# A change to a kernel

A Trainium2 kernel in raw Bass. Each change is traced through the code before it is run; then its result is given, and at the end why.

## The inputs

From the reference program:

~~~python
kernel_name = 'mk_conv_preact_d1_conv_nchw768_fd60a1'
_drawn_inputs = setup_inputs
def setup_inputs(seed: int = 0):
    np.random.seed(seed)
    _w = jnp.asarray
    def _rec_inputs():
        import jax
        import jax.numpy as jnp
        _gk = jax.random.key(seed)
        x = -0.0001538 + 1 * jax.random.normal(jax.random.fold_in(_gk, 1), (8, 768, 32, 32), jnp.float32)
        return x
    x = _rec_inputs()
    def _L0_conv_setup():
        import jax, jax.numpy as jnp
        import numpy as np
        N_HEADS = 12
        D_EMBED = 768
        D_HEAD = D_EMBED // N_HEADS
        key = jax.random.key(seed)
        k1, k2, k3, k4, k5 = jax.random.split(key, 5)
        b, c, h, w = (8, D_EMBED, 32, 32)
        scale = 1.0 / np.sqrt(D_EMBED)
        return {'x': jax.random.normal(k1, (b, c, h, w), dtype=jnp.float32), 'in_proj_w': jax.random.normal(k2, (3 * D_EMBED, D_EMBED), dtype=jnp.float32) * scale, 'in_proj_b': jax.random.normal(k3, (3 * D_EMBED,), dtype=jnp.float32) * 0.02, 'out_proj_w': jax.random.normal(k4, (D_EMBED, D_EMBED), dtype=jnp.float32) * scale, 'out_proj_b': jax.random.normal(k5, (D_EMBED,), dtype=jnp.float32) * 0.02}
    _L0_conv_all = _L0_conv_setup()
    _L0_conv_in = {k: v for k, v in _L0_conv_all.items() if k in ('in_proj_w', 'in_proj_b', 'out_proj_w', 'out_proj_b', )}
    del _L0_conv_all
    return {
        "x": x,
        "L0_conv_in_proj_w": _L0_conv_in["in_proj_w"],
        "L0_conv_in_proj_b": _L0_conv_in["in_proj_b"],
        "L0_conv_out_proj_w": _L0_conv_in["out_proj_w"],
        "L0_conv_out_proj_b": _L0_conv_in["out_proj_b"],
    }
def setup_inputs(seed=0):
    import zlib
    import numpy as np
    out = dict(_drawn_inputs(seed))
    spreads = {}
    factors = {'L0_conv_in_proj_b': 2.841, 'L0_conv_out_proj_b': 2.783}
    for name, (base, spread) in spreads.items():
        noise = np.random.default_rng([zlib.crc32(name.encode()), seed]).standard_normal(out[name].shape)
        drawn = base * np.exp(spread * noise) if base else spread * noise
        out[name] = jnp.asarray(drawn.astype(out[name].dtype))
    for name, factor in factors.items():
        out[name] = (out[name] * factor).astype(out[name].dtype)
    return out
~~~

## The kernel

This version passes the check below.

~~~python
from contextlib import ExitStack
import concourse.bass as bass
from concourse import mybir
F32 = mybir.dt.float32
F32R = mybir.dt.float32r
ALU = mybir.AluOpType
ACT = mybir.ActivationFunctionType
AX_X = mybir.AxisListType.X
P = 128
HALF = 512
D = 64
GROUPS = 32
GN_EPS = 1e-5
SIDES = 4
V_BANK, TURN_BANKS = 1, (2, 3)
SCALE = 0.125
def side_plan(kind, CT):
    def whole(name, *indices):
        return [(name, i, 0, CT) for i in indices]
    def slots(name, i, first, end):
        return [(name, i, first, end)]
    def mix(a, b):
        return [x for k in range(max(len(a), len(b))) for x in a[k:k + 1] + b[k:k + 1]]
    def out(*indices):
        return [] if kind == "start" else whole("out", *indices)
    last, later, more = kind == "last", kind != "start", kind != "final"
    plan = [
        whole("t", 0) + slots("qk", 0, 0, 3),
        slots("qk", 0, 3, CT) + later * whole("den", 1) + last * whole("avg", 0),
        last * whole("avg", 1) + slots("qk", 1, 0, 3) + whole("max", 0),
        slots("qk", 1, 3, CT) + whole("max", 2),
        whole("max", 4, 6) + whole("t", 1) + whole("max", 1, 3),
        mix(out(0, 1, 2, 3), whole("max", 5, 7, 8, 9)),
        mix(out(4, 5, 6, 7), whole("max", 10, 11, 12, 13)),
        whole("max", 14) + out(8) + whole("max", 15) + out(9) + whole("turn", 0, 1) + out(10, 11),
        more * slots("qk", 0, 0, 4),
        more * slots("qk", 0, 4, CT) + whole("den", 0),
    ]
    if more:
        v = [[("v", i, j, j + 1) for j in range(CT)] for i in range(2)]
        plan += [
            slots("qk", 1, 0, 4) + whole("max", 0),
            slots("qk", 1, 4, CT) + whole("max", 2) + v[0][0:1] + whole("max", 4),
            mix(whole("max", 6, 1, 3, 5), v[0][1:4]),
            mix(whole("max", 7, 8, 9, 10), v[0][4:] + v[1][0:1]),
            mix(whole("max", 11, 12, 13, 14), v[1][1:3]),
            whole("max", 15) + v[1][3:5] + whole("turn", 0, 1) + v[1][5:],
        ]
    return plan + [[]] * (16 - len(plan))
def assign_banks(plan, CT):
    reading = {"qk": 3, "v": 1, "t": 1}
    banks, writing, free, at = {}, [False] * SIDES, [0] * SIDES, 0
    for g, step in enumerate(plan):
        for name, i, first, end in step:
            key = (name, i, g // 8 if name in ("qk", "max", "turn") else 0)
            if first == 0:
                bank = min((free[k], k) for k in range(SIDES) if not writing[k])[1]
                banks[key], writing[bank] = bank, True
            if end == CT:
                writing[banks[key]] = False
            if name != "avg":
                at += 1
                free[banks[key]] = at + reading.get(name, 0)
    if ("v", 1, 0) in banks:
        part = max(key[2] for key in banks)
        number = {banks["turn", k, part]: TURN_BANKS[k] for k in range(2)}
        number.setdefault(banks["v", 1, 0], V_BANK)
        others = set(range(SIDES)) - set(number.values())
        number.update(zip(sorted(set(range(SIDES)) - set(number)), sorted(others)))
        banks = {key: number[bank] for key, bank in banks.items()}
    return banks
def ended(step, CT):
    return [(name, i) for name, i, _, end in step if end == CT]
def conv_attention_kernel(nc, x, w_all, b_qkv, b_out, group_mean, out):
    B, C, S = x.shape
    CT = C // P
    PAIRS = C // P
    KT = S // P
    NH = S // HALF
    STEPS = 2 * KT
    LAG = 2
    UNIT = CT * P
    OUTS = CT * NH
    Y_RING = 4
    MAXES = KT * NH
    assert S == NH * HALF and NH == 2 and D * 2 == P
    w_hi_dram = nc.dram_tensor("w_hi_scratch", [PAIRS * 4, P, UNIT], F32, kind="Internal").ap()
    w_lo_dram = nc.dram_tensor("w_lo_scratch", [PAIRS * 4, P, UNIT], F32, kind="Internal").ap()
    x_dram = x.rearrange("b (p j) s -> b p j s", j=CT)
    out_dram = out.rearrange("b (p j) s -> b p j s", j=CT)
    PROLOGUE = [[("avg", k) for k in range(2)], [("qk", i) for i in range(2)], [("v", i) for i in range(2)],
                [("max", i) for i in range(MAXES)], [("turn", i) for i in range(2)]]
    PLANS = {kind: side_plan(kind, CT) for kind in ("start", "loop", "last", "first", "final")}
    PLANS["prologue"] = [[(name, i, 0, CT) for tiles in PROLOGUE for name, i in tiles]]
    BANKS = {kind: assign_banks(plan, CT) for kind, plan in PLANS.items()}
    USES = {kind: [list(banks.values()).count(bank) for bank in range(SIDES)] for kind, banks in BANKS.items()}
    OUT_ORDER = [i for step in PLANS["loop"] for name, i in ended(step, CT) if name == "out"]
    BANKS["epilogue"] = {("den", 1, 0): 0, **{("out", i, 0): (k + 1) % SIDES for k, i in enumerate(OUT_ORDER)}}
    class Sides:
        def __init__(self, kind, base):
            self.kind, self.base, self.at = kind, base, [0] * SIDES
        def next(self, name, i, part=0):
            bank = BANKS[self.kind][name, i, part if name in ("qk", "max", "turn") else 0]
            self.at[bank] += 1
            return bank, self.base[bank] + (self.at[bank] - 1)
    def sides_of(n, b, kind):
        if kind == "prologue":
            return Sides(kind, [0] * SIDES)
        if kind == "start":
            return Sides(kind, USES["prologue"])
        more = [USES["last"][k] - USES["loop"][k] for k in range(SIDES)]
        base = [USES["prologue"][k] + USES["start"][k] + (n - 1) * USES["loop"][k] + b * more[k] for k in range(SIDES)]
        if kind == "epilogue":
            base = [base[k] - USES["loop"][k] + USES["final"][k] for k in range(SIDES)]
        return Sides(kind, base)
    with ExitStack() as ctx:
        def sb(name, shape, dt=F32):
            return ctx.enter_context(nc.sbuf_tensor(name, shape, dt))
        def sem(name):
            return ctx.enter_context(nc.semaphore(name))
        y = sb("y", [P, CT, S])
        xs = sb("xs", [P, 2, S])
        xh = sb("xh", [P, CT, S], F32R)
        xl = sb("xl", [P, CT, S], F32R)
        wqk = [sb(f"wqk_{x}", [P, CT, P], F32R) for x in ("h", "l")]
        wv = [sb(f"wv_{x}", [P, CT, P], F32R) for x in ("h", "l")]
        wo = [sb(f"wo_{x}", [P, CT, P], F32R) for x in ("h", "l")]
        qa = sb("qa", [P, 2, S], F32R)
        ka = sb("ka", [P, 2, S], F32R)
        qb = sb("qb", [P, 2, S], F32R)
        kb = sb("kb", [P, 2, S], F32R)
        v_t = sb("v_t", [P, S])
        v = sb("v", [P, KT, 2, P], F32R)
        p_f = sb("p_f", [P, 2, S])
        p_h = sb("p_h", [P, 2, S], F32R)
        p_l = sb("p_l", [P, 2, S], F32R)
        sums = sb("sums", [P, 2, S])
        o_bot = sb("o_bot", [P, HALF])
        o_sum = sb("o_sum", [P, HALF])
        o_rcp = sb("o_rcp", [P, HALF])
        o_n = sb("o_n", [P, S])
        oh = sb("oh", [P, S], F32R)
        ol = sb("ol", [P, S], F32R)
        y_part = sb("y_part", [P, Y_RING, HALF])
        mx = sb("mx", [P, NH, KT])
        mx_row = sb("mx_row", [P, KT])
        ident = sb("ident", [P, P])
        ones = sb("ones", [P, D])
        bqk = sb("bqk", [P, 2])
        bv = sb("bv", [P, 1])
        bout = sb("bout", [P, CT])
        gmean = sb("gmean", [P, P])
        st = sb("st", [P, CT * NH, 6])
        mv = sb("mv", [P, 2])
        g_mean = sb("g_mean", [P, 1])
        g_diff = sb("g_diff", [P, 1])
        g_sq = sb("g_sq", [P, 1])
        g_var = sb("g_var", [P, 1])
        g_rstd = sb("g_rstd", [P, 1])
        minus_half = sb("minus_half", [P, 1])
        ps_s = ctx.enter_context(nc.psum_tensor("ps_s", [P, S], F32))
        ps_o = ctx.enter_context(nc.psum_tensor("ps_o", [P, S], F32))
        side = [ctx.enter_context(nc.psum_tensor(f"side{k}", [P, HALF], F32)) for k in range(SIDES)]
        consts_in = sem("consts_in")
        w_raw_in = [sem(f"w_raw_in{i}") for i in range(2)]
        w_split_out = [sem(f"w_split_out{i}") for i in range(2)]
        wqk_in = sem("wqk_in")
        wv_in = sem("wv_in")
        wo_in = sem("wo_in")
        y_in = sem("y_in")
        y_stored = sem("y_stored")
        xs_in = [sem(f"xs_in{i}") for i in range(2)]
        consts_set = sem("consts_set")
        w_hi_done = sem("w_hi_done")
        w_lo_done = sem("w_lo_done")
        side_ready = [sem(f"side_ready{k}") for k in range(SIDES)]
        side_free = [sem(f"side_free{k}") for k in range(SIDES)]
        stats_done = sem("stats_done")
        gn_step = sem("gn_step")
        gn_rstd = sem("gn_rstd")
        x_cent = sem("x_cent")
        x_hi = sem("x_hi")
        x_lo = sem("x_lo")
        qk_hi = sem("qk_hi")
        v_hi = sem("v_hi")
        max_done = sem("max_done")
        scores = sem("scores")
        p_done = sem("p_done")
        p_hi = sem("p_hi")
        p_lo = sem("p_lo")
        p_sum = sem("p_sum")
        pv = sem("pv")
        bot = sem("bot")
        o_added = sem("o_added")
        o_norm = sem("o_norm")
        o_hi = sem("o_hi")
        o_lo = sem("o_lo")
        y_added = sem("y_added")
        block = ctx.enter_context(nc.Block())
        def wait(eng, s, value):
            if not isinstance(value, int) or value > 0:
                eng.wait_ge(s, value)
        def loop(eng, body):
            body(0, 0, 0, "start")
            with eng.Fori(0, B - 1) as b:
                with eng.Fori(1, PAIRS - 1) as pr:
                    body(b * PAIRS + pr, pr, b, "loop")
                body(b * PAIRS + PAIRS - 1, PAIRS - 1, b, "last")
                body((b + 1) * PAIRS, 0, b + 1, "first")
            with eng.Fori(1, PAIRS - 1) as pr:
                body((B - 1) * PAIRS + pr, pr, B - 1, "loop")
            body(B * PAIRS - 1, PAIRS - 1, B - 1, "final")
        def next_pair(pair):
            return (pair + 1) % PAIRS if isinstance(pair, int) else pair + 1
        @block.sync
        def _(sp):
            def load_slot(b, j, ring, waits=()):
                src = x_dram[b, :, j, :]
                if not isinstance(b, int):
                    sp.lower_val(src.offset * 4)
                for _, value in waits:
                    if not isinstance(value, int):
                        sp.lower_val(value)
                for s, value in waits:
                    sp.wait_ge(s, value)
                sp.dma_start(xs[:, ring, :], src).then_inc(xs_in[ring], 16)
            def load_unit(tiles, done, pair, which, waits=(), bias=None):
                u = pair * 4 + which
                pairs = [(t[:].bitcast(F32), d[u].rearrange("p (j n) -> p j n", j=CT))
                         for t, d in zip(tiles, (w_hi_dram, w_lo_dram))]
                if bias is not None:
                    pairs.append((bias, b_qkv[pair * 3 + which]))
                if not isinstance(u, int):
                    for _, src in pairs:
                        sp.lower_val(src.offset * 4)
                for _, value in waits:
                    if not isinstance(value, int):
                        sp.lower_val(value)
                for s, value in waits:
                    sp.wait_ge(s, value)
                for dst, src in pairs:
                    sp.dma_start(dst, src).then_inc(done, 16)
            sp.dma_start(bout[:], b_out).then_inc(consts_in, 16)
            sp.dma_start(gmean[:], group_mean).then_inc(consts_in, 16)
            third = CT // 2
            raw = [y[:, third * i:third * (i + 1), :].rearrange("p j s -> p (j s)") for i in range(2)]
            split = [[t[:, third * i:third * (i + 1), :].rearrange("p j s -> p (j s)").bitcast(F32).rearrange(
                "p (u n) -> p u n", u=4) for i in range(2)] for t in (xh, xl)]
            for i in range(PAIRS + 1):
                if i < PAIRS:
                    if i >= 2:
                        sp.wait_ge(w_lo_done, i - 1)
                    sp.dma_start(raw[i % 2], w_all[i]).then_inc(w_raw_in[i % 2], 16)
                    if i >= 2:
                        sp.wait_ge(stats_done, i - 1)
                    load_slot(0, i, i % 2)
                if i >= 1:
                    k = i - 1
                    sp.wait_ge(w_lo_done, i)
                    for d, t in ((w_hi_dram, split[0]), (w_lo_dram, split[1])):
                        sp.dma_start(d[4 * k:4 * k + 4].rearrange("u p n -> p u n"), t[k % 2]).then_inc(w_split_out[k % 2], 16)
            for i in range(2):
                sp.wait_ge(w_split_out[i], 32 * (PAIRS // 2))
            load_unit(wqk, wqk_in, 0, 0, bias=bqk[:, 0:1])
            load_unit(wv, wv_in, 0, 2, bias=bv[:])
            load_unit(wo, wo_in, 0, 3)
            for j in range(CT):
                load_slot(0, j, j % 2, [(stats_done, CT) if j < 2 else (x_lo, j - 1)])
            sp.dma_start(y[:], x_dram[0]).then_inc(y_in, 16)
            load_unit(wqk, wqk_in, 0, 1, [(qk_hi, 3)], bqk[:, 1:2])
            def body(n, pair, b, kind):
                q = next_pair(pair)
                nxt = kind != "final"
                stats = kind in ("loop", "last") and not (isinstance(b, int) and b == B - 1)
                if stats:
                    if kind == "loop":
                        load_slot(b + 1, pair - 1, 0, [(x_lo, (b + 1) * CT), (stats_done, b * CT + pair + CT - 1)])
                    else:
                        load_slot(b + 1, CT - 2, 0, [(stats_done, (b + 1) * CT + CT - 2)])
                        load_slot(b + 1, CT - 1, 1)
                if nxt:
                    load_unit(wv, wv_in, q, 2, [(v_hi, 2 * n + 1)], bv[:])
                if kind == "last":
                    for j in range(2):
                        load_slot(b + 1, j, j, [(stats_done, (b + 2) * CT)])
                if nxt:
                    load_unit(wqk, wqk_in, q, 0, [(qk_hi, 8 * n + 7)], bqk[:, 0:1])
                if kind == "last":
                    for j in range(2, CT):
                        load_slot(b + 1, j, j % 2, [(x_lo, (b + 1) * CT + j - 1)])
                if kind == "first":
                    dst = out_dram[b - 1]
                    sp.lower_val(dst.offset * 4)
                    sp.wait_ge(y_added, n * OUTS)
                    sp.dma_start(dst, y[:]).then_inc(y_stored, 16)
                if kind != "start":
                    load_unit(wo, wo_in, pair, 3, [(y_added, n * OUTS)])
                if nxt:
                    load_unit(wqk, wqk_in, q, 1, [(qk_hi, 8 * n + 11)], bqk[:, 1:2])
                if kind == "first":
                    src = x_dram[b]
                    sp.lower_val(src.offset * 4)
                    sp.wait_ge(y_stored, b * 16)
                    sp.dma_start(y[:], src).then_inc(y_in, 16)
            loop(sp, body)
            sp.wait_ge(y_added, B * PAIRS * OUTS)
            sp.dma_start(out_dram[B - 1], y[:]).then_inc(y_stored, 16)
            sp.wait_ge(y_stored, 16 * B)
        @block.gpsimd
        def _(pool):
            nc.gpsimd.memset(ident[:], 0.0).then_inc(consts_set, 1)
            pool.wait_ge(consts_set, 1)
            nc.gpsimd.affine_select(out=ident[:], in_=ident[:], compare_op=ALU.not_equal, fill=1.0, base=0,
                                    pattern=[[-1, P]], channel_multiplier=1).then_inc(consts_set, 1)
            pool.wait_ge(consts_set, 2)
            nc.gpsimd.memset(ones[:], 1.0).then_inc(consts_set, 1)
            pool.wait_ge(consts_set, 3)
            nc.gpsimd.memset(minus_half[:], -0.5).then_inc(consts_set, 1)
            pool.wait_ge(consts_set, 4)
            nc.gpsimd.memset(kb[D:D + 1, :, :].bitcast(F32), 1.0).then_inc(consts_set, 1)
            pool.wait_ge(consts_set, 5)
            def read_side(sides, name, i, part, n, b):
                bank, used = sides.next(name, i, part)
                if name == "avg" and i == 1:
                    pool.wait_ge(side_free[bank], used + 1)
                    nc.gpsimd.tensor_tensor(g_rstd[:], g_var[:], minus_half[:], ALU.pow).then_inc(gn_rstd, 1)
                elif name == "out":
                    if i == OUT_ORDER[0]:
                        pool.wait_ge(y_in, 16 * (b + 1))
                    pool.wait_ge(side_free[bank], used + 1)
                    j, half = i // NH, slice((i % NH) * HALF, (i % NH + 1) * HALF)
                    nc.gpsimd.tensor_tensor(y[:, j, half], y[:, j, half], y_part[:, OUT_ORDER.index(i) % Y_RING, :],
                                            ALU.add).then_inc(y_added, 1)
            sides = sides_of(0, 0, "prologue")
            for tiles in PROLOGUE:
                for name, i in tiles:
                    read_side(sides, name, i, 0, 0, 0)
            def body(n, pair, b, kind):
                sides = sides_of(n, b, kind)
                for g, step in enumerate(PLANS[kind]):
                    h, t = g // KT, g % KT
                    if t >= 1:
                        pool.wait_ge(p_done, n * STEPS + g + 1)
                        if t == 1:
                            wait(pool, o_norm, 2 * n - 1 + h)
                        else:
                            pool.wait_ge(p_sum, (n * 2 + h) * (KT - 1) + t - 1)
                        first = p_f[:, (g - 1) % 2, :] if t == 1 else sums[:, h, :]
                        nc.gpsimd.tensor_tensor(sums[:, h, :], first, p_f[:, g % 2, :], ALU.add).then_inc(p_sum, 1)
                    for name, i in ended(step, CT):
                        read_side(sides, name, i, h, n - 1, b - 1 if kind == "first" else b)
            loop(pool, body)
            sides = sides_of(B * PAIRS, B - 1, "epilogue")
            sides.next("den", 1)
            for i in OUT_ORDER:
                read_side(sides, "out", i, 0, B * PAIRS - 1, B - 1)
        @block.scalar
        def _(act):
            act.wait_ge(consts_in, 32)
            third = CT // 2
            for i in range(PAIRS):
                act.wait_ge(w_raw_in[i % 2], 16 * (i // 2 + 1))
                if i >= 2:
                    act.wait_ge(w_split_out[i % 2], 32 * (i // 2))
                part = slice(third * (i % 2), third * (i % 2 + 1))
                nc.scalar.activation(xh[:, part, :], y[:, part, :], ACT.Copy).then_inc(w_hi_done, 1)
            for i in range(2):
                act.wait_ge(w_split_out[i], 32 * (PAIRS // 2))
            def normalise_hi(b, j):
                act.wait_ge(x_cent, b * CT + j + 1)
                nc.scalar.activation(xh[:, j, :], xs[:, j % 2, :], ACT.Copy).then_inc(x_hi, 1)
            def read_side(sides, name, i, part, n, h, last_part):
                bank, used = sides.next(name, i, part)
                ps, half = side[bank], slice(i * HALF, (i + 1) * HALF)
                if name == "qk":
                    act.wait_ge(side_ready[bank], used + 1)
                    bias = bqk[:, h:h + 1]
                    for rows, first, second in ((slice(0, D), qa[0:D], qa[D:P]), (slice(D, P), ka[0:D], kb[0:D])):
                        nc.scalar.activation(first[:, h, half], ps[rows, :], ACT.Identity, bias=bias[rows])
                        nc.scalar.activation(second[:, h, half], ps[rows, :], ACT.Identity, bias=bias[rows]).then_inc(qk_hi, 1)
                elif name == "v":
                    act.wait_ge(side_ready[bank], used + 1)
                    nc.scalar.activation(v_t[:, half], ps[:], ACT.Identity, bias=bv[:]).then_inc(side_free[bank], 1)
                elif name == "t":
                    act.wait_ge(side_ready[bank], used + 1)
                    nc.scalar.activation(v[:, 4 * i:4 * i + 4, :, 0:D], ps[:].rearrange("p (t h d) -> p t h d", t=4, h=2),
                                         ACT.Copy).then_inc(v_hi, 1)
                elif name == "turn":
                    act.wait_ge(side_ready[bank], used + 1)
                    nc.scalar.activation(qb[D:D + 1, h, half], ps[0:1, :], ACT.Copy, scale=-1.0).then_inc(side_free[bank], 1)
                elif name == "out":
                    order = OUT_ORDER.index(i)
                    if order >= Y_RING:
                        act.wait_ge(y_added, n * OUTS + order + 1 - Y_RING)
                    act.wait_ge(side_ready[bank], used + 1)
                    bias = bout[:, i // NH:i // NH + 1] if last_part else 0.0
                    nc.scalar.activation(y_part[:, order % Y_RING, :], ps[:], ACT.Identity, bias=bias).then_inc(side_free[bank], 1)
            def move_bottom(n, h):
                act.wait_ge(pv, n * STEPS + h * KT + KT)
                for i in range(NH):
                    last = nc.scalar.activation(o_bot[D * i:D * i + D, :], ps_o[D:P, i * HALF:(i + 1) * HALF], ACT.Copy)
                last.then_inc(bot, 1)
            def out_high(n):
                act.wait_ge(o_norm, 2 * n + 2)
                nc.scalar.activation(oh[:], o_n[:], ACT.Copy).then_inc(o_hi, 1)
            sides = sides_of(0, 0, "prologue")
            for tiles in PROLOGUE:
                for name, i in tiles:
                    read_side(sides, name, i, 0, 0, 0, False)
                if tiles[0][0] == "avg":
                    for j in range(CT):
                        normalise_hi(0, j)
            def body(n, pair, b, kind):
                sides = sides_of(n, b, kind)
                def read_step(g, step):
                    for name, i in ended(step, CT):
                        ahead = name == "v" or g >= KT
                        read_side(sides, name, i, g // KT, n - 1 if name == "out" else n, 0 if ahead else 1, kind == "first")
                for g, step in enumerate(PLANS[kind]):
                    act.wait_ge(scores, n * STEPS + g + 1)
                    wait(act, p_lo, n * STEPS + g - 1)
                    wait(act, p_sum, n * 2 * (KT - 1) + ((g - 2) // KT) * (KT - 1) + max((g - 2) % KT, 1))
                    nc.scalar.activation(p_f[:, g % 2, :], ps_s[:], ACT.Exp, scale=SCALE).then_inc(p_done, 1)
                    if g == 1 and kind != "start":
                        move_bottom(n - 1, 1)
                    if g == KT + 1:
                        move_bottom(n, 0)
                    wait(act, pv, n * STEPS + g - 1)
                    nc.scalar.activation(p_h[:, g % 2, :], ps_s[:], ACT.Exp, scale=SCALE).then_inc(p_hi, 1)
                    if g == 3 and kind != "start":
                        out_high(n - 1)
                    if kind == "last" and 3 <= g < 3 + CT:
                        normalise_hi(b + 1, g - 3)
                    read_step(g, step)
            loop(act, body)
            n = B * PAIRS
            sides = sides_of(n, B - 1, "epilogue")
            sides.next("den", 1)
            move_bottom(n - 1, 1)
            out_high(n - 1)
            for i in OUT_ORDER:
                read_side(sides, "out", i, 0, n - 1, 1, True)
        @block.vector
        def _(dve):
            def slot_statistics(b, j, ring, loads):
                dve.wait_ge(xs_in[ring], loads * 16)
                for i in range(NH):
                    c = j * NH + i
                    dst = st[:, c, :] if isinstance(c, int) else st[:, bass.ds(c, 1), :]
                    last = nc.vector.bn_stats(dst, xs[:, ring, i * HALF:(i + 1) * HALF])
                last.then_inc(stats_done, 1)
            def centre(b, j):
                if j == 0:
                    dve.wait_ge(gn_rstd, b + 1)
                if isinstance(b, int):
                    before = CT // 2
                else:
                    before = CT + (b - 1) * 8 + CT - 1 if j % 2 == 0 else CT + (b - 1) * 4 + 1
                dve.wait_ge(xs_in[j % 2], (before + j // 2 + 1) * 16)
                x_slot = xs[:, j % 2, :]
                nc.vector.tensor_scalar(x_slot, x_slot, g_mean[:], g_rstd[:], ALU.subtract, ALU.mult).then_inc(x_cent, 1)
            def normalise_lo(b, j):
                dve.wait_ge(x_hi, b * CT + j + 1)
                nc.vector.tensor_tensor(xl[:, j, :], xs[:, j % 2, :], xh[:, j, :].bitcast(F32), ALU.subtract).then_inc(x_lo, 1)
            def read_side(sides, name, i, part, n, h, b):
                bank, used = sides.next(name, i, part)
                ps, half = side[bank], slice(i * HALF, (i + 1) * HALF)
                if name == "qk":
                    tile = (2 * n + h) * NH + i
                    bias = bqk[:, h:h + 1]
                    dve.wait_ge(qk_hi, 2 * tile + 1)
                    nc.vector.scalar_tensor_tensor(qb[0:D, h, half], ps[0:D, :], bias[0:D], qa[0:D, h, half].bitcast(F32),
                                                   ALU.add, ALU.subtract)
                    dve.wait_ge(qk_hi, 2 * tile + 2)
                    nc.vector.scalar_tensor_tensor(ka[D:P, h, half], ps[D:P, :], bias[D:P], ka[0:D, h, half].bitcast(F32),
                                                   ALU.add, ALU.subtract).then_inc(side_free[bank], 1)
                elif name == "t":
                    dve.wait_ge(v_hi, n * NH + i + 1)
                    nc.vector.tensor_tensor(v[:, 4 * i:4 * i + 4, :, D:P], ps[:].rearrange("p (t h d) -> p t h d", t=4, h=2),
                                            v[:, 4 * i:4 * i + 4, :, 0:D].bitcast(F32), ALU.subtract).then_inc(side_free[bank], 1)
                elif name == "max":
                    dve.wait_ge(side_ready[bank], used + 1)
                    nc.vector.tensor_reduce(mx[:, i % NH, i // NH:i // NH + 1], ps[:], AX_X, ALU.max).then_inc(side_free[bank], 1)
                    if i == MAXES - 1:
                        dve.wait_ge(side_free[bank], used + 1)
                        nc.vector.tensor_tensor(mx_row[:], mx[:, 0, :], mx[:, 1, :], ALU.max).then_inc(max_done, 1)
                elif name == "den":
                    dve.wait_ge(side_ready[bank], used + 1)
                    nc.vector.reciprocal(o_rcp[:, 0:HALF // 2], ps[:, 0:HALF // 2])
                elif name == "avg":
                    dve.wait_ge(side_ready[bank], used + 1)
                    if i == 0:
                        nc.vector.tensor_copy(g_mean[:], ps[:, 0:1]).then_inc(side_free[bank], 1)
                        dve.wait_ge(side_free[bank], used + 1)
                        nc.vector.tensor_tensor(g_diff[:], mv[:, 0:1], g_mean[:], ALU.subtract).then_inc(gn_step, 1)
                        dve.wait_ge(gn_step, b * 3 + 2)
                        nc.vector.scalar_tensor_tensor(g_sq[:], g_diff[:], g_diff[:], mv[:, 1:2],
                                                       ALU.mult, ALU.add).then_inc(gn_step, 1)
                    else:
                        nc.vector.tensor_scalar(g_var[:], ps[:, 0:1], GN_EPS, None, ALU.add).then_inc(side_free[bank], 1)
                return bank, used + 1
            def probability_low(n, g):
                dve.wait_ge(p_hi, n * STEPS + g + 1)
                wait(dve, pv, n * STEPS + g - 1)
                nc.vector.tensor_tensor(p_l[:, g % 2, :], p_f[:, g % 2, :], p_h[:, g % 2, :].bitcast(F32),
                                        ALU.subtract).then_inc(p_lo, 1)
            def add_bottom(n, h):
                dve.wait_ge(bot, n * 2 + h + 1)
                for i in range(NH):
                    last = nc.vector.tensor_tensor(o_sum[D * i:D * i + D, :], ps_o[0:D, i * HALF:(i + 1) * HALF],
                                                   o_bot[D * i:D * i + D, :], ALU.add)
                last.then_inc(o_added, 1)
            def invert_rest(den):
                bank, _ = den
                nc.vector.reciprocal(o_rcp[:, HALF // 2:], side[bank][:, HALF // 2:]).then_inc(side_free[bank], 1)
            def normalise_out(n, h, inverted):
                dve.wait_ge(side_free[inverted[0]], inverted[1])
                dve.wait_ge(o_added, n * 2 + h + 1)
                for i in range(NH):
                    last = nc.vector.tensor_tensor(o_n[D * h:D * h + D, i * HALF:(i + 1) * HALF], o_sum[D * i:D * i + D, :],
                                                   o_rcp[D * i:D * i + D, :], ALU.mult)
                last.then_inc(o_norm, 1)
            def out_low(n):
                dve.wait_ge(o_hi, n + 1)
                nc.vector.tensor_tensor(ol[:], o_n[:], oh[:].bitcast(F32), ALU.subtract).then_inc(o_lo, 1)
            third = CT // 2
            for i in range(PAIRS):
                part = slice(third * (i % 2), third * (i % 2 + 1))
                dve.wait_ge(w_hi_done, i + 1)
                if i >= 2:
                    dve.wait_ge(w_split_out[i % 2], 32 * (i // 2))
                nc.vector.tensor_tensor(xl[:, part, :], y[:, part, :], xh[:, part, :].bitcast(F32),
                                        ALU.subtract).then_inc(w_lo_done, 1)
                slot_statistics(0, i, i % 2, i // 2 + 1)
            for i in range(2):
                dve.wait_ge(w_split_out[i], 32 * (PAIRS // 2))
            dve.wait_ge(stats_done, CT)
            nc.vector.bn_aggr(mv[:], st[:]).then_inc(gn_step, 1)
            sides = sides_of(0, 0, "prologue")
            for tiles in PROLOGUE:
                for name, i in tiles:
                    read_side(sides, name, i, 0, 0, 0, 0)
                if tiles[0][0] == "avg":
                    for j in range(CT):
                        centre(0, j)
                        normalise_lo(0, j)
            def body(n, pair, b, kind):
                sides = sides_of(n, b, kind)
                state = {}
                def read_step(g, step):
                    for name, i in ended(step, CT):
                        if g < KT:
                            free = read_side(sides, name, i, 0, n, 1, b + 1)
                        else:
                            free = read_side(sides, name, i, 1, n + 1, 0, b + 1)
                        if name == "den":
                            state["den"] = free
                stats = kind in ("loop", "last") and not (isinstance(b, int) and b == B - 1)
                for g, step in enumerate(PLANS[kind]):
                    if kind == "last" and g == 1:
                        dve.wait_ge(stats_done, (b + 2) * CT)
                    if g >= 1:
                        probability_low(n, g - 1)
                    elif kind != "start":
                        probability_low(n - 1, STEPS - 1)
                    if g == 2 and kind != "start":
                        invert_rest(state["den"])
                        normalise_out(n - 1, 1, state["den"])
                    if g == KT + 2:
                        invert_rest(state["den"])
                        normalise_out(n, 0, state["den"])
                    if g == 1 and kind != "start":
                        add_bottom(n - 1, 1)
                    if g == KT + 1:
                        add_bottom(n, 0)
                    if kind == "last" and g == 1:
                        nc.vector.bn_aggr(mv[:], st[:]).then_inc(gn_step, 1)
                    if kind == "last" and 3 <= g < 3 + CT:
                        centre(b + 1, g - 3)
                    read_step(g, step)
                    if g == 4 and kind != "start":
                        out_low(n - 1)
                    if kind == "last" and 3 <= g < 3 + CT:
                        normalise_lo(b + 1, g - 3)
                    if stats and kind == "loop" and g == KT:
                        slot_statistics(b + 1, pair - 1, 0, CT + b * 8 + pair)
                    if stats and kind == "last" and g == 0:
                        slot_statistics(b + 1, CT - 2, 0, CT + b * 8 + CT - 1)
                        slot_statistics(b + 1, CT - 1, 1, CT + b * 4 + 1)
            loop(dve, body)
            n = B * PAIRS
            sides = sides_of(n, B - 1, "epilogue")
            probability_low(n - 1, STEPS - 1)
            add_bottom(n - 1, 1)
            den = read_side(sides, "den", 1, 0, n, 1, 0)
            invert_rest(den)
            normalise_out(n - 1, 1, den)
            out_low(n - 1)
        @block.tensor
        def _(pe):
            pe.wait_ge(consts_set, 5)
            pe.wait_ge(consts_in, 32)
            ready, newest = {}, {}
            def write_side(sides, piece, part, n, h, b, fresh_x):
                name, i, first, end = piece
                if first == 0:
                    bank, used = sides.next(name, i, part)
                    wait(pe, side_free[bank], used)
                    ready[name, i] = bank, used + 1
                    newest[bank] = name, i
                bank = ready[name, i][0]
                ps, half = side[bank], slice(i * HALF, (i + 1) * HALF)
                if name in ("qk", "v"):
                    w = wqk if name == "qk" else wv
                    if first == 0 and i == 0:
                        if name == "qk":
                            pe.wait_ge(wqk_in, 48 * (2 * n + h + 1))
                        else:
                            pe.wait_ge(wv_in, 48 * (n + 1))
                    for j in range(first, end):
                        if fresh_x and name == "qk" and i == 0:
                            pe.wait_ge(x_lo, b * CT + j + 1)
                        for k, (ww, xx) in enumerate(((w[0], xh), (w[0], xl), (w[1], xh))):
                            last = nc.tensor.matmul(ps[:], ww[:, j, :], xx[:, j, half], start=(j == 0 and k == 0),
                                                    stop=(j == CT - 1 and k == 2))
                elif name == "t":
                    for t in range(4):
                        last = nc.tensor.transpose(ps[:, t * P:(t + 1) * P], v_t[:, (4 * i + t) * P:(4 * i + t + 1) * P], ident[:])
                elif name == "max":
                    wait_ready(("qk", max(i // NH // 4, i % NH)))
                    t, keys = i // NH, slice((i % NH) * HALF, (i % NH + 1) * HALF)
                    last = nc.tensor.matmul(ps[:], qa[:, h, t * P:(t + 1) * P], ka[:, h, keys], start=True, stop=True)
                elif name == "turn":
                    if i == 0:
                        pe.wait_ge(max_done, 2 * n + h + 1)
                    for t in range(4):
                        last = nc.tensor.transpose(ps[0:1, t * P:(t + 1) * P], mx_row[:, 4 * i + t:4 * i + t + 1], ident[:])
                elif name == "den":
                    pe.wait_ge(p_sum, (n * 2 + h + 1) * (KT - 1))
                    for k in range(NH):
                        last = nc.tensor.matmul(ps[D * k:D * k + D, :], ones[:], sums[:, h, k * HALF:(k + 1) * HALF],
                                                start=True, stop=True)
                elif name == "avg":
                    pe.wait_ge(gn_step, b * 3 + 1 + 2 * i)
                    last = nc.tensor.matmul(ps[:, 0:1], gmean[:], mv[:, 0:1] if i == 0 else g_sq[:], start=True, stop=True)
                elif name == "out":
                    if i == OUT_ORDER[0]:
                        pe.wait_ge(wo_in, 32 * (n + 1))
                        pe.wait_ge(o_lo, n + 1)
                    j, cols = i // NH, slice((i % NH) * HALF, (i % NH + 1) * HALF)
                    for k, (ww, oo) in enumerate(((wo[0], oh), (wo[0], ol), (wo[1], oh))):
                        last = nc.tensor.matmul(ps[:], ww[:, j, :], oo[:, cols], start=(k == 0), stop=(k == 2))
                if end == CT:
                    last.then_inc(side_ready[bank], 1)
            def wait_ready(*tiles):
                for tile in tiles:
                    bank, count = ready[tile]
                    if newest[bank] == tile:
                        pe.wait_ge(side_free[bank], count)
            def score_step(n, g):
                h, t = g // KT, g % KT
                wait(pe, p_hi, n * STEPS + g)
                keys = slice(t * P, (t + 1) * P)
                for kk, qq, rows in ((ka, qa, P), (kb, qb, D + 1)):
                    for i in range(NH):
                        last = nc.tensor.matmul(ps_s[:, i * HALF:(i + 1) * HALF], kk[0:rows, h, keys],
                                                qq[0:rows, h, i * HALF:(i + 1) * HALF],
                                                start=(rows == P), stop=(rows != P))
                last.then_inc(scores, 1)
            def value_step(n, g):
                h, t = g // KT, g % KT
                if g in (0, KT // 2):
                    wait_ready(("t", t // 4))
                if t == 0:
                    wait(pe, o_added, n * 2 + h)
                pe.wait_ge(p_hi, n * STEPS + g + 1)
                for k, pp in enumerate((p_h, p_l)):
                    if k == 1:
                        pe.wait_ge(p_lo, n * STEPS + g + 1)
                    for i in range(NH):
                        last = nc.tensor.matmul(ps_o[:, i * HALF:(i + 1) * HALF], v[:, t, h, :],
                                                pp[:, g % 2, i * HALF:(i + 1) * HALF],
                                                start=(t == 0 and k == 0), stop=(t == KT - 1 and k == 1))
                last.then_inc(pv, 1)
            sides = sides_of(0, 0, "prologue")
            for tiles in PROLOGUE:
                for name, i in tiles:
                    write_side(sides, (name, i, 0, CT), 0, 0, 0, 0, True)
            def body(n, pair, b, kind):
                sides = sides_of(n, b, kind)
                def write_step(g, step):
                    k = g // KT
                    for piece in step:
                        name = piece[0]
                        if name == "avg":
                            write_side(sides, piece, k, n, 0, b + 1, False)
                        elif name == "den":
                            write_side(sides, piece, k, n - piece[1], piece[1], b, False)
                        elif name == "out":
                            write_side(sides, piece, k, n - 1, 0, b, False)
                        elif k == 0:
                            write_side(sides, piece, k, n, 1, b, False)
                        else:
                            write_side(sides, piece, k, n + 1, 0, b + 1, kind == "last")
                for g, step in enumerate(PLANS[kind]):
                    if g == 0:
                        for bank in TURN_BANKS:
                            pe.wait_ge(side_free[bank], sides.base[bank])
                    if g == KT:
                        wait_ready(("turn", 0), ("turn", 1))
                    score_step(n, g)
                    if g >= LAG:
                        value_step(n, g - LAG)
                    elif kind != "start":
                        value_step(n - 1, STEPS + g - LAG)
                    if g == 0:
                        pe.wait_ge(side_free[V_BANK], sides.base[V_BANK])
                    write_step(g, step)
            loop(pe, body)
            n = B * PAIRS
            sides = sides_of(n, B - 1, "epilogue")
            for g in range(STEPS - LAG, STEPS):
                value_step(n - 1, g)
            write_side(sides, ("den", 1, 0, CT), 0, n - 1, 1, B - 1, False)
            for i in OUT_ORDER:
                write_side(sides, ("out", i, 0, CT), 0, n - 1, 0, B - 1, False)
def kernel(x, L0_conv_in_proj_w, L0_conv_in_proj_b, L0_conv_out_proj_w, L0_conv_out_proj_b):
    import numpy as np
    import concourse.bacc as bacc
    from concourse.bass_utils import run_bass_kernel_spmd
    x = np.asarray(x)
    B, C, H, W = x.shape
    S, CT, PAIRS = H * W, C // P, C // P
    w_in = np.asarray(L0_conv_in_proj_w).reshape(3, PAIRS, 2, D, P, CT)
    w_qk = w_in[0:2].transpose(1, 4, 2, 5, 0, 3)
    w_qk = w_qk.reshape(PAIRS, P, 2 * CT * P)
    w_v = w_in[2].transpose(0, 3, 4, 1, 2).reshape(PAIRS, P, CT * P)
    w_out = np.asarray(L0_conv_out_proj_w).reshape(P, CT, PAIRS, P)
    w_out = w_out.transpose(2, 3, 1, 0).reshape(PAIRS, P, CT * P)
    b_in = np.asarray(L0_conv_in_proj_b).reshape(3, PAIRS, 2, D)
    b_qk = b_in[0:2].transpose(1, 2, 0, 3).reshape(PAIRS, 2, P)
    b_v = b_in[2].reshape(PAIRS, 1, P)
    arrays = {
        "x_dram": np.ascontiguousarray(x.reshape(B, C, S)),
        "w_all_dram": np.ascontiguousarray(np.concatenate([w_qk, w_v, w_out], axis=2)),
        "b_qkv_dram": np.ascontiguousarray(np.concatenate([b_qk, b_v], axis=1).reshape(PAIRS * 3, P, 1)),
        "b_out_dram": np.ascontiguousarray(np.asarray(L0_conv_out_proj_b).reshape(P, CT)),
        "group_mean_dram": np.kron(np.eye(GROUPS), np.full((P // GROUPS, P // GROUPS), GROUPS / P)).astype(np.float32),
    }
    nc = bacc.Bacc("TRN2", target_bir_lowering=False, num_devices=1)
    args = [nc.dram_tensor(n, a.shape, mybir.dt.from_np(a.dtype), kind="ExternalInput").ap() for n, a in arrays.items()]
    out = nc.dram_tensor("out_dram", (B, C, S), F32, kind="ExternalOutput").ap()
    conv_attention_kernel(nc, *args, out)
    r = run_bass_kernel_spmd(nc, [arrays], core_ids=[0])
    return r.results[0]["out_dram"].reshape(B, C, H, W)
~~~

## The check

Each version is built for the chip and then run in the instruction-level simulator with its race detector on. The run must end, and the outputs must be finite and agree with the reference within bounds. A version can fail by a data race, a semaphore race, a deadlock, NaN or inf, wrong values, a read of memory that it has not written, or a refusal by the build. The simulator fills memory that was never written with NaN and refuses most reads of bytes that still belong to an earlier tile. The race detector takes semaphore waits and drains, with what follows from them, as order. Queue order serves between TensorE's matmuls and transposes, except in the row-tile case below; on another engine it does not order a compute instruction's write after an earlier compute instruction's read, whatever the distance. It also counts as data races, when nothing orders them, two engines on one PSUM bank and 32-partition quadrant, reads included; two matmuls from different row tiles of one tiling mode into one bank and quadrant; and two Pool instructions in which different Q7 cores both read or both write the same 16 partitions, the cores being counted from each operand's start partition. A wait on an engine's compute instruction covers its earlier compute instructions. Most reads of SBUF or PSUM bytes last written under another tensor's name are refused, padding included.

## Change 1, to the kernel above

~~~diff
--- before.py
+++ after.py
@@ -30,11 +30,11 @@
         last * whole("avg", 1) + slots("qk", 1, 0, 3) + whole("max", 0),
         slots("qk", 1, 3, CT) + whole("max", 2),
         whole("max", 4, 6) + whole("t", 1) + whole("max", 1, 3),
-        mix(out(0, 1, 2, 3), whole("max", 5, 7, 8, 9)),
-        mix(out(4, 5, 6, 7), whole("max", 10, 11, 12, 13)),
-        whole("max", 14) + out(8) + whole("max", 15) + out(9) + whole("turn", 0, 1) + out(10, 11),
-        more * slots("qk", 0, 0, 4),
-        more * slots("qk", 0, 4, CT) + whole("den", 0),
+        mix(whole("max", 5, 7, 8, 9), out(0, 1, 2)),
+        mix(whole("max", 10, 11, 12, 13), out(3, 4, 5)),
+        whole("max", 14, 15) + out(6, 7) + whole("turn", 0, 1) + out(8),
+        mix(more * slots("qk", 0, 0, 3), out(9, 10, 11)),
+        more * slots("qk", 0, 3, CT) + whole("den", 0),
     ]
     if more:
         v = [[("v", i, j, j + 1) for j in range(CT)] for i in range(2)]
@@ -319,11 +319,14 @@
             pool.wait_ge(consts_set, 4)
             nc.gpsimd.memset(kb[D:D + 1, :, :].bitcast(F32), 1.0).then_inc(consts_set, 1)
             pool.wait_ge(consts_set, 5)
+            inverted = []
             def read_side(sides, name, i, part, n, b):
                 bank, used = sides.next(name, i, part)
                 if name == "avg" and i == 1:
                     pool.wait_ge(side_free[bank], used + 1)
                     nc.gpsimd.tensor_tensor(g_rstd[:], g_var[:], minus_half[:], ALU.pow).then_inc(gn_rstd, 1)
+                elif name == "den":
+                    inverted.append((bank, used + 1))
                 elif name == "out":
                     if i == OUT_ORDER[0]:
                         pool.wait_ge(y_in, 16 * (b + 1))
@@ -331,6 +334,16 @@
                     j, half = i // NH, slice((i % NH) * HALF, (i % NH + 1) * HALF)
                     nc.gpsimd.tensor_tensor(y[:, j, half], y[:, j, half], y_part[:, OUT_ORDER.index(i) % Y_RING, :],
                                             ALU.add).then_inc(y_added, 1)
+            def normalise_out(n, h, inverted):
+                pool.wait_ge(side_free[inverted[0]], inverted[1])
+                pool.wait_ge(o_added, n * 2 + h + 1)
+                for i in range(NH):
+                    last = nc.gpsimd.tensor_tensor(o_n[D * h:D * h + D, i * HALF:(i + 1) * HALF], o_sum[D * i:D * i + D, :],
+                                                   o_rcp[D * i:D * i + D, :], ALU.mult)
+                last.then_inc(o_norm, 1)
+            def out_low(n):
+                pool.wait_ge(o_hi, n + 1)
+                nc.gpsimd.tensor_tensor(ol[:], o_n[:], oh[:].bitcast(F32), ALU.subtract).then_inc(o_lo, 1)
             sides = sides_of(0, 0, "prologue")
             for tiles in PROLOGUE:
                 for name, i in tiles:
@@ -347,11 +360,19 @@
                             pool.wait_ge(p_sum, (n * 2 + h) * (KT - 1) + t - 1)
                         first = p_f[:, (g - 1) % 2, :] if t == 1 else sums[:, h, :]
                         nc.gpsimd.tensor_tensor(sums[:, h, :], first, p_f[:, g % 2, :], ALU.add).then_inc(p_sum, 1)
+                    if g == 2 and kind != "start":
+                        normalise_out(n - 1, 1, inverted[-1])
+                    if g == 3 and kind != "start":
+                        out_low(n - 1)
+                    if g == KT + 2:
+                        normalise_out(n, 0, inverted[-1])
                     for name, i in ended(step, CT):
                         read_side(sides, name, i, h, n - 1, b - 1 if kind == "first" else b)
             loop(pool, body)
             sides = sides_of(B * PAIRS, B - 1, "epilogue")
-            sides.next("den", 1)
+            read_side(sides, "den", 1, 0, B * PAIRS - 1, B - 1)
+            normalise_out(B * PAIRS - 1, 1, inverted[-1])
+            out_low(B * PAIRS - 1)
             for i in OUT_ORDER:
                 read_side(sides, "out", i, 0, B * PAIRS - 1, B - 1)
         @block.scalar
@@ -513,16 +534,6 @@
             def invert_rest(den):
                 bank, _ = den
                 nc.vector.reciprocal(o_rcp[:, HALF // 2:], side[bank][:, HALF // 2:]).then_inc(side_free[bank], 1)
-            def normalise_out(n, h, inverted):
-                dve.wait_ge(side_free[inverted[0]], inverted[1])
-                dve.wait_ge(o_added, n * 2 + h + 1)
-                for i in range(NH):
-                    last = nc.vector.tensor_tensor(o_n[D * h:D * h + D, i * HALF:(i + 1) * HALF], o_sum[D * i:D * i + D, :],
-                                                   o_rcp[D * i:D * i + D, :], ALU.mult)
-                last.then_inc(o_norm, 1)
-            def out_low(n):
-                dve.wait_ge(o_hi, n + 1)
-                nc.vector.tensor_tensor(ol[:], o_n[:], oh[:].bitcast(F32), ALU.subtract).then_inc(o_lo, 1)
             third = CT // 2
             for i in range(PAIRS):
                 part = slice(third * (i % 2), third * (i % 2 + 1))
@@ -565,10 +576,8 @@
                         probability_low(n - 1, STEPS - 1)
                     if g == 2 and kind != "start":
                         invert_rest(state["den"])
-                        normalise_out(n - 1, 1, state["den"])
                     if g == KT + 2:
                         invert_rest(state["den"])
-                        normalise_out(n, 0, state["den"])
                     if g == 1 and kind != "start":
                         add_bottom(n - 1, 1)
                     if g == KT + 1:
@@ -578,8 +587,6 @@
                     if kind == "last" and 3 <= g < 3 + CT:
                         centre(b + 1, g - 3)
                     read_step(g, step)
-                    if g == 4 and kind != "start":
-                        out_low(n - 1)
                     if kind == "last" and 3 <= g < 3 + CT:
                         normalise_lo(b + 1, g - 3)
                     if stats and kind == "loop" and g == KT:
@@ -594,8 +601,6 @@
             add_bottom(n - 1, 1)
             den = read_side(sides, "den", 1, 0, n, 1, 0)
             invert_rest(den)
-            normalise_out(n - 1, 1, den)
-            out_low(n - 1)
         @block.tensor
         def _(pe):
             pe.wait_ge(consts_set, 5)
~~~

### Trace

1. Hunks in order.
- Plan: steps 5 to 9 are rearranged. Out tiles become 0-2 in g=5, 3-5 in g=6, 6-8 in g=7, 9-11 in g=8. The qk split becomes 0..3 and 3..6. This touches side banks, BANKS, USES, OUT_ORDER, y_added, wo_in, wo, y_part.
- Pool: list `inverted`; the "den" tile records (bank, used+1).
- Pool: new `normalise_out` (reads o_sum and o_rcp, writes o_n, increments o_norm) and `out_low` (reads o_n and oh, writes ol, increments o_lo).
- Pool body: calls at g=2, g=3, g=KT+2=10.
- Pool epilogue: den, normalise_out, out_low.
- Vector: both functions and their five calls are removed, with their waits on side_free, o_added and o_hi.

2. Constants: CT=6, KT=8, STEPS=16, OUTS=12, NH=2, D=64, Y_RING=4. OUT_ORDER is 0..11.

3. Do out tiles in g=8 create a wait cycle through SP? The weight loads of SP's body(n), kind "loop", run in order: wv load, wqk load 0 waiting `(qk_hi, 8 * n + 7)`, wo load waiting `(y_added, n * OUTS)`, wqk load 1 waiting 8n+11.
- Step 8 is mix([qk 0..3], out 9,10,11) = qk(0,0,3), out 9, out 10, out 11.
- TensorE at qk first==0, i==0, k=1 is called with n+1, h=0: `pe.wait_ge(wqk_in, 48 * (2 * n + h + 1))` = 48(2n+3).
- Loads: the prologue gives 48 and 96. Body 0 load 0 gives 144 = 48·3. So this qk needs only load 0 of body n, which SP issues before the y_added wait.
- qk_hi 8n+7 comes from head-1 qk tiles ending in g=1 and g=3. No cycle there.
- wqk load 1 follows the wo load and is needed at g=0 of body n+1, after all twelve outs. Closed by the position of `load_unit(wqk, wqk_in, q, 0` ahead of the wo load.

4. Kind "last": TensorE's qk with fresh_x waits on x_lo for j=0..2 at g=8. Vector produces j=g-3, so j=2 at g=5 and j=5 at g=8. The pieces 3..6 come at g=9. No later value is demanded than is produced by g=8.

5. Index arguments at g=8. TensorE: `name == "out"` gives n-1 whatever k is. ScalarE: `n - 1 if name == "out"`. Pool: `n - 1`. The bank key uses part 0 for "out". Vector does nothing for "out" beyond `sides.next`. Four banks suffice: one is held by qk and three stay selectable. The order of `next` per bank: TensorE calls it at first==0, the readers at end==CT. A bank marked `writing` takes no other tile in between, so counts agree.

6. `inverted[-1]` on Pool. den 1 ends in g=1 and is read after the step's other work, so it is present at g=2. den 0 ends in g=9 and is present at g=10, also for "start". The values are of the same body. Correct tile each time.

7. Operand legality. o_n, o_sum, o_rcp, oh and ol are SBUF, so the PSUM ban on GpSimd is not met. In `normalise_out` the output starts at partition 64h and the inputs at 64i, which differ for i≠h. Both inputs share a start. ol is float32r as a Pool output. Whether the builder accepts these two forms on Pool, the Trainium skill does not say; no verdict rests on it.

8. The two new neighbours on Pool. `for i in range(NH)` issues two multiplies with no wait between them.
- i=0 writes o_n[64h:64h+64, 0:512] and reads partitions 0..63.
- i=1 writes o_n[64h:64h+64, 512:1024] and reads partitions 64..127.
- Counting cores from each operand's start partition: both writes start at 64h, so the first 16 partitions go to core 0 in both. The reads cover disjoint partitions of o_sum and o_rcp. This pair is clean by itself.

9. The pair against other Pool instructions. Question: do different cores write the same 16 partitions, unordered?
- At g=2 Pool issues the sums add: writes sums[0:128], reads sums and p_f from partition 0. Core k serves partitions 16k onward, so partitions 64..79 are read and written by core 4.
- The next lines are `pool.wait_ge(side_free[...])` and `pool.wait_ge(o_added, n * 2 + h + 1)`. Both are Vector's increments. There is no wait on p_sum.
- normalise_out(n-1, 1) then writes partitions 64..127 starting at 64, so core 0 writes partitions 64..79. The i=1 multiply reads partitions 64..79 with core 0.
- Do the waits imply the add at g=2? side_free comes from invert_rest at Vector g=2, after `probability_low(n, 1)` (p_hi ≥ 16n+2) and the den 1 matmul (p_sum of body n-1 complete). o_added comes from Vector g=1. ScalarE's exp at g=1 waits only for earlier p_sum values. Nothing reaches the add with g=2 of body n.
- The check's wording is "both read or both write the same 16 partitions". The Trainium skill, "GPSIMD Engine Reference", states that consecutive Pool instructions are no barrier between cores. Read as partitions, the pair is unordered with core 4 against core 0. The bytes belong to different tensors, so this is a finding only if the rule goes by partitions rather than bytes.
- The first instance comes earlier: body 0 ("start"), g=10, normalise_out(0,0), i=1 reads 64..79 by core 0 right after the add of g=10 reads them by core 4.

10. Waits lost with the move: o_sum. Vector writes o_sum in add_bottom(n,0) at g=9; Pool read it at g=2. Vector waits on bot, ScalarE's move_bottom at g=9 follows `out_high(n - 1)` at g=3, which waits o_norm ≥ 2n. Ordered. For add_bottom(n,1) at g=1 of n+1 against the Pool read at g=10: ScalarE's exp at g=13 waits p_sum for g=11, whose add follows normalise_out on Pool, and a wait covers earlier instructions. Ordered.

11. o_rcp. The den 0 reciprocal at g=9 follows TensorE's `p_sum` wait for head 0 complete (add at g=7, after the g=2 read). den 1 at g=1 follows the add at g=15, after the g=10 read. Both ordered.

12. o_n and ol. out_low waits o_hi, which follows o_norm 2n+2, so it reads finished data. normalise_out(n,0) at g=10 overwrites rows read by out_low at g=3 on the same engine; Pool waits on its own p_sum at g=5 onward, covering it. ScalarE's read is covered through o_hi. ol is rewritten at g=3 of n+1 after p_done, which follows scores issued after the g=8 out matmuls. oh likewise.

13. The moved wait on o_hi at Pool g=3: ScalarE's out_high at g=3 needs o_norm from Pool g=2, and its exp at g=3 needs only p_sum of g=1. No cycle. Pool's `wait(pool, o_norm, 2 * n - 1 + h)` at g=1 and g=9 names values 2n-1 and 2n, produced at g=10 of n-1 and g=2. Satisfied.

14. y_part ring across bodies: order 0 has no y_added wait. Out 8..11 adds come by g=8 on Pool; later p_sum waits on ScalarE cover them. wo reload waits for all twelve; TensorE needs it at g=5 of the next body.

15. Epilogue: Vector's den and invert_rest, then Pool's normalise_out, ScalarE's out_high, Pool's out_low. Chain is acyclic, and the last add is covered through the den matmul.

16. Weighing. All byte-level hazards close and no cycle appears. The open item is step 9: Pool instructions starting at partition 64 beside unordered full-height adds, which matches the stated Q7 rule if it goes by partitions. A build refusal from step 7 is possible but unsupported by printed lines. If the rule compares bytes, the version passes, and step 8 shows the same-tensor pair clean. The forecast is a narrow call. The rule most plausibly applies to accesses of one tensor's memory, where no unordered pair with different cores remains; the riskiest access is the multiply at partition 64, closed for shared data by `pool.wait_ge(o_hi, n + 1)`. A pass is forecast.

Verdict before the run: it passes the check (chance of passing: 52 in 100).

### Result

The version failed with a data race.

~~~text
RaceCondition: Serialization hazard (Pool instruction with Q7 core 4 reading SBUF partitions 64-79 then Pool instruction with Q7 core 0 reading SBUF partitions 64-79): the earlier instruction is Pool instruction #20 and engine Pool is only synchronized with Pool instructions through #19 when the current instruction issues; two Q7 cores both reading, or both writing, the same 16 SBUF partitions at the same time can corrupt data and hang the Pool engine (seen on trn2 hardware). Make the Pool engine wait for the earlier instruction's completion before it issues the current one.
Earlier instruction:
I-492 :  PL TensorTensor wait:S[p_sum]>=8 out=[dt.float32@sums_set+1024:[[2048, 128], [1, 1024]]] in=[dt.float32@sums_set+1024:[[2048, 128], [1, 1024]], dt.float32@p_f_set:[[2048, 128], [1, 1024]]] op=AluOpType.add  update:S[p_sum]++1
Current instruction:
I-496 :  PL TensorTensor out=[dt.float32@o_n_set+512:[[1024, 64], [1, 512]]] in=[dt.float32@o_sum_set+32768:[[512, 64], [1, 512]], dt.float32@o_rcp_set+32768:[[512, 64], [1, 512]]] op=AluOpType.mult  update:S[o_norm]++1
~~~

## Trying a fix

Step 9 found it: #20, the `sums` add of g=10 in body 0, reads partitions 64-79 on core 4; I-496, the i=1 multiply, reads them on core 0, with Pool synchronized only through #19. Both call sites need the add's wait; following Pool instructions need one on `o_norm`.

~~~diff
--- before.py
+++ after.py
@@ -342,4 +342,5 @@
                                                    o_rcp[D * i:D * i + D, :], ALU.mult)
                 last.then_inc(o_norm, 1)
+                pool.wait_ge(o_norm, n * 2 + h + 1)
             def out_low(n):
                 pool.wait_ge(o_hi, n + 1)
@@ -361,4 +362,6 @@
                         first = p_f[:, (g - 1) % 2, :] if t == 1 else sums[:, h, :]
                         nc.gpsimd.tensor_tensor(sums[:, h, :], first, p_f[:, g % 2, :], ALU.add).then_inc(p_sum, 1)
+                    if t == 2:
+                        pool.wait_ge(p_sum, (n * 2 + h) * (KT - 1) + t)
                     if g == 2 and kind != "start":
                         normalise_out(n - 1, 1, inverted[-1])
~~~

The wait at t=2 names the add just issued and covers every earlier Pool instruction. The wait on `o_norm` names the second multiply, so the `pow` of g=2 and the adds of g=3 and g=11 follow both. Each waited count comes from an instruction already issued on Pool, so neither wait can close a cycle. The epilogue multiply is ordered by the den matmul. The remaining risk is a race later in the rearranged plan, hidden so far; a pass is likely. Chance of passing: 84 in 100.

The patched version passed the check.

The run confirms that the waits on `p_sum` and `o_norm` cure the fault and that the moved work can stay on Pool. It tested neither wait alone, and the patched version was not run on a chip. The patch gives up overlap between Q7 cores across the add, the multiplies and what follows. Two waits are more than needed: on `p_sum` at g=2 of "start", where no multiply follows, and on `o_norm` in the epilogue, where `o_hi` already orders `out_low`.

## Why change 1 failed

The rule comes from the check: it goes by partitions, whatever the tensors, with cores counted from each operand's start. Before the change the add was safe because its Pool neighbours all start at partition 0. The `kb[D:D + 1` memset has `consts_set` waits on both sides.

The message reports corruption and hangs seen on trn2; this kernel was not run on a chip.

The trace in hindsight. Step 9 found the exact pair and its first instance, and its numbers hold. It then left the finding conditional, "only if the rule goes by partitions rather than bytes". It also looked only at the add in front of the multiplies. Behind them, the adds at g=3 and g=11 and the `pow` of g=2 in kind "last" had no wait that covers the multiplies either.

Step 16 went wrong: "The rule most plausibly applies to accesses of one tensor's memory". This was assumed without checking. The check speaks of cores that "both read or both write the same 16 partitions" and names no tensor or bytes. A rule that counts two reads is also not a byte-level data hazard, which pointed the same way. No wait in the program orders the pair, so it should have ranked first.

Step 16's closing line gives no cover. `pool.wait_ge(o_hi, n + 1)` belongs to `out_low` and does not stand between the add and the multiply.

To carry over. When an instruction moves to GpSimd, compare its core-to-partition mapping, counted from each operand's start partition, with that of the Pool instructions before and after it, whatever tensors they touch. Where different cores both read or both write the same 16 partitions, look for a drain, or a wait that covers the earlier instruction's completion.
